# A change to a kernel

A Trainium2 kernel in Tile. Each change is traced through the code before it is run; then its result is given, and at the end why.

## The inputs

From the reference program:

~~~python
kernel_name = 'mk_gps_d1_gnn_r8_bff6d9'
~~~

The reference program's inputs, by name, type and shape:

~~~text
x: float32 [384, 1024]
src: int32 [12288]
dst: int32 [12288]
edge_type_5: int32 [12288]
L0_gnn_edge_type_weights: float32 [4]
L0_gnn_wq: float32 [1024, 1024]
L0_gnn_bq: float32 [1024]
L0_gnn_wk: float32 [1024, 1024]
L0_gnn_bk: float32 [1024]
L0_gnn_wv: float32 [1024, 1024]
L0_gnn_bv: float32 [1024]
L0_gnn_wiq: float32 [1024, 1024]
L0_gnn_biq: float32 [1024]
L0_gnn_wik: float32 [1024, 1024]
L0_gnn_bik: float32 [1024]
L0_gnn_wiv: float32 [1024, 1024]
L0_gnn_biv: float32 [1024]
L0_gnn_wo: float32 [1024, 1024]
L0_gnn_bo: float32 [1024]
L0_mix_Wq: float32 [1024, 1024]
L0_mix_bq: float32 [1024]
L0_mix_Wk: float32 [1024, 1024]
L0_mix_bk: float32 [1024]
L0_mix_Wv: float32 [1024, 1024]
L0_mix_bv: float32 [1024]
L0_mix_Wo: float32 [1024, 1024]
L0_mix_bo: float32 [1024]
L0_ffn_base_W: float32 [1024, 1024]
L0_ffn_base_b: float32 [1024]
L0_ffn_disc_mu: float32 [8, 1024]
L0_ffn_disc_sigma: float32 [8, 1024]
L0_ffn_down_W: float32 [8, 1024, 64]
L0_ffn_down_b: float32 [8, 64]
L0_ffn_up_W: float32 [8, 64, 1024]
L0_ffn_up_b: float32 [8, 1024]
L0_ffn_conv_W: float32 [8, 1024, 1024]
L0_ffn_conv_b: float32 [8, 1024]
~~~

## The kernel

This version passes the check below.

~~~python
from contextlib import ExitStack
import numpy as np
import concourse.bass as bass
import concourse.tile as tile
from concourse import mybir
from concourse.masks import make_identity
F32 = mybir.dt.float32
F32R = mybir.dt.float32r
I32 = mybir.dt.int32
AF = mybir.ActivationFunctionType
ALU = mybir.AluOpType
AX = mybir.AxisListType
PSUM = bass.MemoryType.PSUM
DRAM = bass.MemoryType.DRAM
N = 384
D = 1024
E = 12288
NC = E // 128
H = 16
NE = 8
R = 64
KC = D // 128
TC = N // 128
WAVE = 4
EPS = 1e-5
NOEDGE = -8e30
MATS = ["mix_q", "mix_k", "mix_v", "mix_o", "wv", "wiv", "wq", "wk", "wiq", "wik", "wo", "base"]
BIAS_COLS = ["mix_bq", "mix_bk", "mix_bv", "bv", "bq", "bk", "biq", "bik", "biv"]
def bcast_rows(ap, offset, n, parts=128):
    return bass.AP(tensor=ap.tensor, offset=ap.offset + offset, ap=[[0, parts], [1, n]])
def gps_layer(tc, A, out):
    nc = tc.nc
    stack = ExitStack()
    pool = lambda name, bufs, **kw: stack.enter_context(tc.tile_pool(name=name, bufs=bufs, **kw))
    bc = lambda ap: ap.bitcast(F32)
    main = pool("main", 1)
    wp = pool("wp", 6)
    dram = pool("dram", 1, space=DRAM)
    psA = pool("psA", 2, space=PSUM)
    psS = pool("psS", 2, space=PSUM)
    psT = pool("psT", 2, space=PSUM)
    psO = pool("psO", 2, space=PSUM)
    def bank(p, name):
        return p.tile([128, 512], F32, tag="b", name=name)
    units = []
    for i in range(KC):
        units += [("mix_q", i), ("mix_k", i), ("mix_v", i)]
    units += [("mix_o", k) for k in range(KC)]
    for m in ["wv", "wiv", "wq", "wk"]:
        units += [(m, k) for k in range(KC)]
    for j in range(KC):
        units += [("wiq", j), ("wik", j)]
    units += [("wo", k) for k in range(KC)]
    pos = {u: i for i, u in enumerate(units)}
    ready = {}
    def split(hi, lo, src):
        nc.scalar.copy(hi, src)
        nc.vector.tensor_tensor(lo, src, bc(hi), op=ALU.subtract)
    def load_unit(src, key, pool_=wp, tags=("wh", "wl"), bufs=None):
        raw = wp.tile([128, D], F32, tag="raw", name="raw", bufs=2)
        nc.sync.dma_start(raw, src)
        wh = pool_.tile([128, D], F32R, tag=tags[0], name="wh", bufs=bufs)
        wl = pool_.tile([128, D], F32R, tag=tags[1], name="wl", bufs=bufs)
        split(wh, wl, raw)
        ready[key] = (wh, wl)
    nxt = [0]
    def prefetch(upto):
        while nxt[0] < len(units) and nxt[0] <= upto:
            m, k = units[nxt[0]]
            load_unit(A["W"][MATS.index(m) * KC + k], units[nxt[0]])
            nxt[0] += 1
    def unit(m, k, ahead=4):
        prefetch(pos[(m, k)] + ahead)
        return ready[(m, k)]
    nc.scalar.preload_act_table_set("natural_log_exp_and_others")
    x = main.tile([128, TC, D], F32, name="x")
    for t, e in enumerate([nc.sync, nc.scalar, nc.gpsimd]):
        e.dma_start(x[:, t], A["x"][t * 128:(t + 1) * 128])
    prefetch(1)
    bcol = main.tile([128, len(BIAS_COLS), KC], F32, name="bcol")
    nc.scalar.dma_start(bcol, A["bcol"].rearrange("p (b k) -> p b k", k=KC))
    bias = lambda name, k: bcol[:, BIAS_COLS.index(name), k:k + 1]
    ident = main.tile([128, 128], F32, name="ident")
    make_identity(nc, ident)
    ones_f = main.tile([128, 128], F32, name="ones_f")
    nc.vector.memset(ones_f, 1.0)
    hsum = main.tile([128, 128], F32R, name="hsum")
    nc.vector.tensor_copy(hsum, ones_f)
    for r in range(2):
        nc.vector.tensor_scalar(hsum[r * 64:r * 64 + 64, (1 - r) * 64:(2 - r) * 64],
                                ones_f[r * 64:r * 64 + 64, :64], 0.0, None, op0=ALU.mult)
    eps = main.tile([128, 1], F32, name="eps")
    nc.vector.memset(eps, EPS)
    mask = main.tile([128, TC, N], F32, name="mask")
    xnh = main.tile([128, KC, N], F32R, tag="xoh", name="xnh")
    xnl = main.tile([128, KC, N], F32R, tag="xol", name="xnl")
    def rstd_of(var, sp, tag):
        ln = sp.tile([128, 1], F32, tag="ln" + tag, name="ln")
        nc.scalar.activation(ln, var, AF.Ln, bias=eps, scale=1.0)
        y = sp.tile([128, 1], F32, tag="y" + tag, name="y")
        nc.scalar.activation(y, ln, AF.Exp, scale=-0.5)
        ve = sp.tile([128, 1], F32, tag="ve" + tag, name="ve")
        nc.vector.tensor_scalar(ve, var, EPS, -0.5, op0=ALU.add, op1=ALU.mult)
        z = sp.tile([128, 1], F32, tag="z" + tag, name="z")
        nc.vector.scalar_tensor_tensor(z, y, ve, y, op0=ALU.mult, op1=ALU.mult)
        r = sp.tile([128, 1], F32, tag="r" + tag, name="r")
        nc.vector.scalar_tensor_tensor(r, z, 1.5, y, op0=ALU.add, op1=ALU.mult)
        return r
    def layernorm(src, dst, sp, tag=""):
        st = sp.tile([128, 2, 6], F32, tag="st" + tag, name="st")
        for c in range(2):
            nc.vector.bn_stats(st[:, c], src[:, c * 512:(c + 1) * 512])
        mv = sp.tile([128, 2], F32, tag="mv" + tag, name="mv")
        nc.vector.bn_aggr(mv, st)
        r = rstd_of(mv[:, 1:2], sp, tag)
        nc.vector.tensor_scalar(dst, src, mv[:, 0:1], r, op0=ALU.subtract, op1=ALU.mult)
    def transpose_tile(src, t, hi, lo, each=None):
        for g in range(2):
            pt = bank(psT, "ptx")
            for q in range(4):
                nc.tensor.transpose(pt[:, q * 128:(q + 1) * 128], src[:, (g * 4 + q) * 128:(g * 4 + q + 1) * 128], ident)
            p3 = pt.rearrange("p (q n) -> p q n", q=4)
            hd = hi[:, g * 4:g * 4 + 4, t * 128:(t + 1) * 128]
            nc.scalar.copy(hd, p3)
            nc.vector.tensor_tensor(lo[:, g * 4:g * 4 + 4, t * 128:(t + 1) * 128], p3, bc(hd), op=ALU.subtract)
            if each is not None:
                each(g, t, p3)
    def s_steps(ps, m, i, xh, xl, wide=N):
        wh, wl = unit(m, i)
        wh = wh.rearrange("p (k o) -> p k o", k=KC)
        wl = wl.rearrange("p (k o) -> p k o", k=KC)
        for k in range(KC):
            nc.tensor.matmul(ps[:, :N], lhsT=wh[:, k], rhs=xh[:, k], start=(k == 0), stop=False)
            nc.tensor.matmul(ps[:, :N], lhsT=wh[:, k], rhs=xl[:, k], start=False, stop=False)
            nc.tensor.matmul(ps[:, :N], lhsT=wl[:, k], rhs=xh[:, k], start=False, stop=(k == KC - 1))
            yield
    def drain(gen):
        for _ in gen:
            pass
    def m_step(ps, w, xh, xl, k, t, start, stop):
        wh, wl = w
        ts = slice(t * 128, (t + 1) * 128)
        for hf in range(2):
            hs = slice(hf * 512, (hf + 1) * 512)
            nc.tensor.matmul(ps[hf], lhsT=xh[:, k, ts], rhs=wh[:, hs], start=start, stop=False)
            nc.tensor.matmul(ps[hf], lhsT=xh[:, k, ts], rhs=wl[:, hs], start=False, stop=False)
        for hf in range(2):
            hs = slice(hf * 512, (hf + 1) * 512)
            nc.tensor.matmul(ps[hf], lhsT=xl[:, k, ts], rhs=wh[:, hs], start=False, stop=stop)
    def m_banks():
        return [[bank(p, "pm") for _ in range(2)] for p in (psA, psS, psO)]
    def m_type(m, xh, xl, done, tail=3):
        ps = m_banks()
        for k in range(KC - tail):
            w = unit(m, k)
            for t in range(TC):
                m_step(ps[t], w, xh, xl, k, t, k == 0, False)
            if k % 2 == 0:
                mask_go(1)
        ws = [unit(m, k, ahead=3) for k in range(KC - tail, KC)]
        for t in range(TC):
            for k in range(KC - tail, KC):
                m_step(ps[t], ws[k - KC + tail], xh, xl, k, t, k == 0, k == KC - 1)
            done(t, ps[t])
    def evac_s(ps, name, k, hi, lo):
        nc.scalar.activation(hi, ps[:, :N], AF.Identity, bias=bias(name, k), scale=1.0)
        nc.vector.scalar_tensor_tensor(lo, ps[:, :N], bias(name, k), bc(hi), op0=ALU.add, op1=ALU.subtract)
    table = dram.tile([N * N, 1], F32, name="table")
    mstack = ExitStack()
    mp = mstack.enter_context(tc.tile_pool(name="mp", bufs=2, side="right"))
    def mask_steps():
        ewb = mp.tile([128, 4], F32, name="ewb", bufs=1)
        nc.gpsimd.dma_start(ewb, bcast_rows(A["ew"], 0, 4))
        eT = mp.tile([128, 3, NC], I32, name="eT", bufs=1)
        nc.gpsimd.dma_start(eT, A["eT"].rearrange("p (a c) -> p a c", a=3))
        sp = mp.tile([128, 4, 4], F32, name="sp", bufs=1)
        nc.vector.tensor_scalar(sp[:, 0], ewb, -1.0, None, op0=ALU.mult)
        nc.vector.tensor_tensor(sp[:, 0], sp[:, 0], ewb, op=ALU.min)
        nc.scalar.activation(sp[:, 1], sp[:, 0], AF.Exp)
        nc.scalar.activation(sp[:, 2], sp[:, 1], AF.Ln, bias=1.0, scale=1.0)
        nc.vector.scalar_tensor_tensor(sp[:, 3], ewb, 0.0, sp[:, 2], op0=ALU.max, op1=ALU.add)
        w8 = mp.tile([128, 4], F32, name="w8", bufs=1)
        nc.vector.tensor_scalar(w8, sp[:, 3], 8.0, None, op0=ALU.mult)
        key = mp.tile([128, NC], F32, name="key", bufs=1)
        nc.vector.scalar_tensor_tensor(key, eT[:, 0], float(N), eT[:, 1], op0=ALU.mult, op1=ALU.add)
        typ = mp.tile([128, NC], F32, name="typ", bufs=1)
        nc.vector.tensor_copy(typ, eT[:, 2])
        val = mp.tile([128, NC], F32, name="val", bufs=1)
        tmp = mp.tile([128, NC], F32, name="tmp", bufs=1)
        nc.vector.tensor_scalar(val, typ, 0.0, w8[:, 3:4], op0=ALU.is_le, op1=ALU.mult)
        for t in range(4):
            nc.vector.tensor_scalar(tmp, typ, float(t + 1), w8[:, t:t + 1],
                                    op0=ALU.is_equal if t < 3 else ALU.is_ge, op1=ALU.mult)
            nc.vector.tensor_add(val, val, tmp)
        yield
        init = mp.tile([128, TC * N], F32, name="init", bufs=1)
        nc.gpsimd.memset(init, NOEDGE)
        w3 = mp.tile([128, 1], F32, name="w3", bufs=1)
        nc.vector.tensor_copy(w3, w8[:, 3:4])
        nc.gpsimd.dma_start(table.rearrange("(p m) o -> p (m o)", p=128), init)
        for t in range(TC):
            diag = bass.AP(tensor=table.tensor, offset=table.offset + t * 128 * (N + 1), ap=[[N + 1, 128], [1, 1]])
            nc.gpsimd.dma_start(diag, w3)
        up = mp.tile([128, WAVE * 128], F32, name="up", bufs=1)
        nc.gpsimd.memset(up, 1.0)
        nc.gpsimd.affine_select(up[:, :128], up[:, :128], pattern=[[1, 128]], base=0, channel_multiplier=-1,
                                compare_op=ALU.is_gt, fill=0.0)
        yield
        dep = mybir.DependencyInfo(mybir.DependencyClass.Sync, mybir.DependencyReason.DATA)
        dup = mp.tile([128, NC], F32, name="dup", bufs=1)
        idx = mp.tile([128, NC], I32, name="idx", bufs=1)
        prev = []
        for wv in range(NC // WAVE):
            gs = slice(wv * WAVE, (wv + 1) * WAVE)
            rs = mp.tile([128, 2, WAVE * 128], I32, name="rs")
            for i, n in enumerate(["src", "dst"]):
                nc.sync.dma_start(rs[:, i], bcast_rows(A[n], wv * WAVE * 128, WAVE * 128))
            rk = mp.tile([128, WAVE * 128], F32, name="rk", bufs=1)
            nc.vector.scalar_tensor_tensor(rk, rs[:, 0], float(N), rs[:, 1], op0=ALU.mult, op1=ALU.add)
            junk = mp.tile([128, WAVE * 128], F32, name="junk", bufs=1)
            for c in range(WAVE):
                L = (WAVE - c) * 128
                g = wv * WAVE + c
                nc.vector.scalar_tensor_tensor(junk[:, :L], rk[:, c * 128:], key[:, g:g + 1], up[:, :L],
                                               op0=ALU.is_equal, op1=ALU.mult, accum_out=dup[:, g:g + 1])
            nc.vector.scalar_tensor_tensor(idx[:, gs], dup[:, gs], float(N * N), key[:, gs], op0=ALU.mult, op1=ALU.add)
            cur = []
            for c in range(WAVE):
                g = wv * WAVE + c
                dma = nc.gpsimd.indirect_dma_start(
                    out=table, out_offset=bass.IndirectOffsetOnAxis(ap=idx[:, g:g + 1], axis=0),
                    in_=val[:, g:g + 1], in_offset=None, bounds_check=N * N - 1, oob_is_err=False)
                for o in cur:
                    tc.declare_no_dep(dma.ins, o.ins, reason="one wave writes each cell at most once")
                for o in prev:
                    tc.add_manual_dep(dma.ins, o.ins.name, dep, reason="a later edge wins")
                cur.append(dma)
            prev = cur
            yield
        rd = nc.gpsimd.dma_start(mask, table.rearrange("(t p m) o -> p t (m o)", p=128, t=TC))
        for o in prev:
            tc.add_manual_dep(rd.ins, o.ins.name, dep, reason="the last edges are in")
        yield
    masker = mask_steps()
    def mask_go(n=1):
        for _ in range(n):
            next(masker, None)
    with tc.tile_pool(name="early", bufs=2) as ep:
        xn = ep.tile([128, TC, D], F32, name="xn", bufs=1)
        for t in range(TC):
            layernorm(x[:, t], xn[:, t], ep)
        for t in range(TC):
            transpose_tile(xn[:, t], t, xnh, xnl)
        prefetch(4)
        brow = ep.tile([128, 2, D], F32, name="brow", bufs=1)
        for i in range(2):
            nc.gpsimd.dma_start(brow[:, i], bcast_rows(A["brow"], i * D, D))
        mask_go(2)
        for i in range(2):
            for t in range(TC):
                nc.gpsimd.tensor_tensor(x[:, t], x[:, t], brow[:, i], op=ALU.add)
        mh = main.tile([128, KC, N], F32R, tag="qh", name="mh")
        ml = main.tile([128, KC, N], F32R, tag="ql", name="ml")
        for i in range(KC):
            sq = []
            for m in "qk":
                ps = bank(psA, "ps")
                drain(s_steps(ps, "mix_" + m, i, xnh, xnl))
                s = ep.tile([128, N], F32, tag="sq" + m, name="sq")
                nc.scalar.activation(s, ps[:, :N], AF.Square, bias=bias("mix_b" + m, i), scale=1.0)
                sq.append(s)
            s2 = ep.tile([128, N], F32, name="s2")
            nc.vector.tensor_tensor(s2, sq[0], sq[1], op=ALU.add)
            ex = ep.tile([128, N], F32, name="ex")
            nc.scalar.activation(ex, s2, AF.Exp, scale=-0.5)
            eh = ep.tile([128, N], F32R, name="eh")
            nc.vector.tensor_copy(eh, ex)
            el = ep.tile([128, N], F32R, name="el")
            nc.vector.tensor_tensor(el, ex, bc(eh), op=ALU.subtract)
            pv = bank(psS, "pv")
            drain(s_steps(pv, "mix_v", i, xnh, xnl))
            pc = bank(psO, "pc")
            nc.tensor.matmul(pc[:, :N], lhsT=hsum, rhs=eh, start=True, stop=False)
            nc.tensor.matmul(pc[:, :N], lhsT=hsum, rhs=el, start=False, stop=True)
            vb = ep.tile([128, N], F32, name="vb")
            nc.scalar.activation(vb, pv[:, :N], AF.Identity, bias=bias("mix_bv", i), scale=1.0)
            cv = ep.tile([128, N], F32, name="cv")
            nc.vector.tensor_tensor(cv, vb, pc[:, :N], op=ALU.mult)
            split(mh[:, i], ml[:, i], cv)
            mask_go(1)
        def done_mix(t, ps):
            for hf in range(2):
                xs = x[:, t, hf * 512:(hf + 1) * 512]
                nc.vector.tensor_tensor(xs, ps[hf], xs, op=ALU.add)
        m_type("mix_o", mh, ml, done_mix)
    vstack = ExitStack()
    vk = vstack.enter_context(tc.tile_pool(name="vk", bufs=1))
    vh = vk.tile([128, KC, N], F32R, tag="vh", name="vh")
    vl = vk.tile([128, KC, N], F32R, tag="vl", name="vl")
    vst = vk.tile([128, TC, H, 128], F32R, name="vst")
    def proj(m, b, hi, lo):
        for i in range(KC):
            ps = bank(psA, "ps")
            drain(s_steps(ps, m, i, xnh, xnl))
            evac_s(ps, b, i, hi[:, i], lo[:, i])
            mask_go(1)
    proj("wv", "bv", vh, vl)
    def done_v(t, ps):
        for hf in range(2):
            p3 = ps[hf].rearrange("p (h d) -> p h d", d=64)
            hd = vst[:, t, hf * 8:(hf + 1) * 8, 0:64]
            nc.scalar.copy(hd, p3)
            nc.vector.tensor_tensor(vst[:, t, hf * 8:(hf + 1) * 8, 64:128], p3, bc(hd), op=ALU.subtract)
    m_type("wiv", vh, vl, done_v)
    qh = main.tile([128, KC, N], F32R, tag="qh", name="qh")
    ql = main.tile([128, KC, N], F32R, tag="ql", name="ql")
    proj("wq", "bq", qh, ql)
    kh = vk.tile([128, KC, N], F32R, tag="vh", name="kh")
    kl = vk.tile([128, KC, N], F32R, tag="vl", name="kl")
    proj("wk", "bk", kh, kl)
    mask_go(NC)
    mstack.close()
    oh = main.tile([128, KC, N], F32R, tag="xoh", name="oh")
    ol = main.tile([128, KC, N], F32R, tag="xol", name="ol")
    astack = ExitStack()
    ap = astack.enter_context(tc.tile_pool(name="ap", bufs=2, side="right"))
    def head_steps(h, q2, k2, ot):
        r = slice(64 * (h % 2), 64 * (h % 2) + 64)
        o = slice(64 - 64 * (h % 2), 128 - 64 * (h % 2))
        nm = ap.tile([128, TC], F32, name="nm")
        sm = ap.tile([128, TC], F32, name="sm")
        rc = ap.tile([128, TC], F32, name="rc")
        pn = []
        for n in range(TC):
            ns = slice(n * 128, (n + 1) * 128)
            ps = bank(psS, "psc")
            for i, (a, b) in enumerate([(0, 0), (0, 1), (1, 0)]):
                nc.tensor.matmul(ps[:, :N], lhsT=q2[a][r, ns], rhs=k2[b][r], start=(i == 0), stop=(i == 2))
            p = ap.tile([128, N], F32, tag="p", name="p", bufs=6)
            nc.vector.tensor_tensor_reduce(out=p, in0=ps[:, :N], in1=mask[:, n], scale=-0.125, scalar=3e38,
                                           op0=ALU.add, op1=ALU.min, accum_out=nm[:, n:n + 1])
            nc.scalar.activation(p, p, AF.Exp, bias=nm[:, n:n + 1], scale=-1.0, accum_out=sm[:, n:n + 1])
            nc.vector.reciprocal(rc[:, n:n + 1], sm[:, n:n + 1])
            nc.vector.tensor_scalar(p, p, rc[:, n:n + 1], None, op0=ALU.mult)
            pn.append(p)
            yield
        yield "softmax"
        pT = []
        for mt in range(TC):
            pt = bank(psT, "pt")
            for n in range(TC):
                nc.tensor.transpose(pt[:, n * 128:(n + 1) * 128], pn[n][:, mt * 128:(mt + 1) * 128], ident)
            ph = ap.tile([128, N], F32R, tag="ph", name="ph", bufs=3)
            nc.scalar.copy(ph, pt[:, :N])
            pl = ap.tile([128, N], F32R, tag="pl", name="pl", bufs=4)
            nc.vector.tensor_tensor(pl, pt[:, :N], bc(ph), op=ALU.subtract)
            pT.append((ph, pl))
            yield
        yield "transposed"
        po = bank(psO, "po")
        for mt in range(TC):
            for i in range(2):
                nc.tensor.matmul(po[:, :N], lhsT=vst[:, mt, h], rhs=pT[mt][i], start=(mt == 0 and i == 0),
                                 stop=(mt == TC - 1 and i == 1))
            yield
        bt = ap.tile([128, N], F32, name="bt")
        nc.scalar.copy(bt[r], po[o, :N])
        nc.vector.scalar_tensor_tensor(ot[r], po[r, :N], bias("biv", h // 2)[r], bt[r], op0=ALU.add, op1=ALU.add)
        yield "done"
    def until(gen, stop):
        for s in gen:
            if s == stop:
                return
    def mix_gens(a, b, na=1, nb=1):
        la = lb = True
        while la or lb:
            for _ in range(na):
                if la:
                    s = next(a, "end")
                    la = s is None
            for _ in range(nb):
                if lb:
                    s = next(b, "end")
                    lb = s is None
    def chain(*gens):
        for g in gens:
            yield from g
    def part(gen):
        for s in gen:
            if s is not None:
                return
            yield
    def qk_tiles(m):
        return [ap.tile([128, N], F32R, tag=m + s, name=m + s) for s in "hl"]
    def attention_stages(j, q2, k2):
        ot = ap.tile([128, N], F32, name="ot", bufs=1)
        a = head_steps(2 * j, q2, k2, ot)
        b = head_steps(2 * j + 1, q2, k2, ot)
        def first():
            yield from part(a)
        def second():
            yield from part(b)
            yield from part(a)
            yield from part(a)
        def third():
            yield from part(b)
            yield from part(b)
        def finish():
            split(oh[:, j], ol[:, j], ot)
        return first, second, third, finish
    prev = None
    for j in range(KC):
        q2 = qk_tiles("q")
        k2 = qk_tiles("k")
        for m, dst, bn, src in (("wiq", q2, "biq", (qh, ql)), ("wik", k2, "bik", (kh, kl))):
            ps = bank(psA, "ps")
            mm = s_steps(ps, m, j, *src)
            if prev is None:
                drain(mm)
            elif m == "wiq":
                mix_gens(prev[0](), mm, 1, 2)
            else:
                mix_gens(prev[1](), mm, 1, 1)
                drain(prev[2]())
            evac_s(ps, bn, j, dst[0], dst[1])
        if prev is not None:
            prev[3]()
        prev = attention_stages(j, q2, k2)
    EARLY = 5
    pw = [[bank(psA, "pm") for _ in range(2)]]
    def wo_early():
        for k in range(EARLY):
            m_step(pw[0], unit("wo", k), oh, ol, k, 0, k == 0, False)
            yield
    we = wo_early()
    mix_gens(prev[0](), part(we), 1, 1)
    drain(prev[1]())
    drain(we)
    drain(prev[2]())
    prev[3]()
    pw += [[bank(p, "pm") for _ in range(2)] for p in (psS, psO)]
    for k in range(EARLY):
        for t in (1, 2):
            m_step(pw[t], ready[("wo", k)], oh, ol, k, t, k == 0, False)
    astack.close()
    vstack.close()
    lp = pool("lp", 1)
    x2h = main.tile([128, KC, N], F32R, tag="qh", name="x2h")
    x2l = main.tile([128, KC, N], F32R, tag="ql", name="x2l")
    ds8 = lp.tile([128, 2, NE, KC], F32, name="ds8")
    nc.gpsimd.dma_start(ds8, A["disc"].rearrange("p (a e k) -> p a e k", a=2, e=NE))
    iv = lp.tile([128, NE, KC], F32, name="iv")
    nc.vector.tensor_tensor(iv, ds8[:, 1], ds8[:, 1], op=ALU.mult)
    nc.vector.reciprocal(iv, iv)
    mi = lp.tile([128, NE, KC], F32, name="mi")
    nc.vector.tensor_tensor(mi, ds8[:, 0], iv, op=ALU.mult)
    mmi = lp.tile([128, NE, KC], F32, name="mmi")
    nc.vector.tensor_tensor(mmi, ds8[:, 0], mi, op=ALU.mult)
    iota = lp.tile([128, NE], F32, name="iota")
    for e in range(NE):
        nc.gpsimd.memset(iota[:, e:e + 1], float(e))
    baseb = lp.tile([65, D], F32, name="baseb")
    nc.gpsimd.dma_start(baseb[64:65], A["brow"][2:3])
    sums = lp.tile([128, 2, TC, KC], F32, name="sums")
    def stats(g, t, p3):
        nc.vector.tensor_reduce(sums[:, 0, t, g * 4:g * 4 + 4], p3, axis=AX.X, op=ALU.add)
        s = lp.tile([128, 4, 128], F32, name="sqx", bufs=2)
        nc.scalar.activation(s, p3, AF.Square)
        nc.vector.tensor_reduce(sums[:, 1, t, g * 4:g * 4 + 4], s, axis=AX.X, op=ALU.add)
    def done_wo(t, ps):
        for hf in range(2):
            xs = x[:, t, hf * 512:(hf + 1) * 512]
            nc.vector.tensor_tensor(xs, ps[hf], xs, op=ALU.add)
        xn2 = lp.tile([128, D], F32, name="xn2", bufs=2)
        layernorm(x[:, t], xn2, lp)
        transpose_tile(xn2, t, x2h, x2l, stats)
    for t in range(TC):
        for k in range(EARLY, KC):
            m_step(pw[t], unit("wo", k), oh, ol, k, t, False, k == KC - 1)
        done_wo(t, pw[t])
    m12 = lp.tile([128, 2, KC], F32, name="m12")
    nc.vector.tensor_tensor(m12, sums[:, :, 0], sums[:, :, 1], op=ALU.add)
    nc.vector.tensor_tensor(m12, m12, sums[:, :, 2], op=ALU.add)
    nc.vector.tensor_scalar(m12[:, 0], m12[:, 0], -2.0 / N, None, op0=ALU.mult)
    nc.vector.tensor_scalar(m12[:, 1], m12[:, 1], 1.0 / N, None, op0=ALU.mult)
    t1 = lp.tile([128, NE, KC], F32, name="t1")
    t2 = lp.tile([128, NE, KC], F32, name="t2")
    nc.vector.tensor_tensor(t1, mi, m12[:, 0:1].broadcast_to([128, NE, KC]), op=ALU.mult)
    nc.vector.tensor_tensor(t2, iv, m12[:, 1:2].broadcast_to([128, NE, KC]), op=ALU.mult)
    nc.vector.tensor_tensor(t1, t1, t2, op=ALU.add)
    nc.vector.tensor_tensor(t1, t1, mmi, op=ALU.add)
    le = lp.tile([128, NE], F32, name="le")
    nc.vector.tensor_reduce(le, t1, axis=AX.X, op=ALU.add)
    pls = bank(psT, "pls")
    nc.tensor.matmul(pls[:, :NE], lhsT=ones_f, rhs=le, start=True, stop=True)
    loss = lp.tile([128, NE], F32, name="loss")
    nc.vector.tensor_scalar(loss, pls[:, :NE], 1.0 / D, None, op0=ALU.mult)
    lmin = lp.tile([128, 1], F32, name="lmin")
    nc.vector.tensor_reduce(lmin, loss, axis=AX.X, op=ALU.min)
    cand = lp.tile([128, NE], F32, name="cand")
    nc.vector.tensor_scalar(cand, loss, lmin, float(NE), op0=ALU.is_gt, op1=ALU.mult)
    nc.vector.tensor_tensor(cand, cand, iota, op=ALU.add)
    ef = lp.tile([128, 1], F32, name="ef")
    nc.vector.tensor_reduce(ef, cand, axis=AX.X, op=ALU.min)
    ei = lp.tile([128, 1], I32, name="ei")
    nc.vector.tensor_copy(ei, ef)
    ex_reg = nc.sync.value_load(ei[0:1, 0:1], min_val=0, max_val=NE - 1)
    pick = lambda a: a[bass.ds(ex_reg, 1)]
    for k in range(KC):
        load_unit(A["W"][MATS.index("base") * KC + k], ("base", k), *((wp,) if k < 5 else (lp, ("bh", "bl"), 3)))
    pb = m_banks()
    def base(t):
        for k in range(KC):
            m_step(pb[t], ready[("base", k)], x2h, x2l, k, t, k == 0, False)
    base(0)
    base(1)
    dn = lp.tile([128, KC, R], F32, name="dn")
    nc.sync.dma_start(dn, pick(A["down"]).rearrange("o p (k r) -> p (o k) r", k=KC))
    dbv = lp.tile([R, 1], F32, name="dbv")
    nc.sync.dma_start(dbv, pick(A["downb"]).rearrange("o r u -> (o r) u"))
    dh = lp.tile([128, KC, R], F32R, name="dh")
    dl = lp.tile([128, KC, R], F32R, name="dl")
    split(dh, dl, dn)
    un = lp.tile([128, KC, R + 1], F32, name="un")
    nc.sync.dma_start(un, pick(A["up"]).rearrange("o p (k r) -> p (o k) r", k=KC))
    uh = lp.tile([128, KC, R + 1], F32R, name="uh")
    ul = lp.tile([128, KC, R + 1], F32R, name="ul")
    split(uh, ul, un)
    cb = lp.tile([65, D], F32, name="cb")
    nc.gpsimd.memset(cb[0:64], 0.0)
    nc.sync.dma_start(cb[64:65], pick(A["convb"]))
    nc.vector.tensor_tensor(cb[64:65], cb[64:65], baseb[64:65], op=ALU.add)
    hps = bank(psT, "hps")
    for k in range(KC):
        nc.tensor.matmul(hps[:R, :N], lhsT=dh[:, k], rhs=x2h[:, k], start=(k == 0), stop=False)
        nc.tensor.matmul(hps[:R, :N], lhsT=dh[:, k], rhs=x2l[:, k], start=False, stop=False)
        nc.tensor.matmul(hps[:R, :N], lhsT=dl[:, k], rhs=x2h[:, k], start=False, stop=(k == KC - 1))
    hr = lp.tile([R, N], F32, name="hr")
    nc.scalar.activation(hr, hps[:R, :N], AF.Relu, bias=dbv, scale=1.0)
    hh = lp.tile([R + 1, N], F32R, name="hh")
    hl = lp.tile([R + 1, N], F32R, name="hl")
    nc.vector.tensor_copy(hh[R:R + 1], ones_f[R:R + 1, 0:1].broadcast_to([1, N]))
    nc.vector.tensor_scalar(hl[R:R + 1], bc(hh[R:R + 1]), 0.0, None, op0=ALU.mult)
    split(hh[:R], hl[:R], hr)
    base(2)
    pM = [bank(psT, "pM") for _ in range(2)]
    for k in range(KC):
        load_unit(pick(A["conv"])[:, k * 128:(k + 1) * 128].rearrange("o p d -> (o p) d"), ("conv", k))
        ch, cl = ready[("conv", k)]
        for i, (a, b) in enumerate([(uh, ch), (uh, cl), (ul, ch)]):
            for hf in range(2):
                nc.tensor.matmul(pM[hf][:R + 1], lhsT=a[:, k], rhs=b[:, hf * 512:(hf + 1) * 512],
                                 start=(k == 0 and i == 0), stop=(k == KC - 1 and i == 2))
    mm = lp.tile([R + 1, D], F32, name="mm")
    Mh = lp.tile([R + 1, D], F32R, name="Mh")
    Ml = lp.tile([R + 1, D], F32R, name="Ml")
    for hf in range(2):
        hs = slice(hf * 512, (hf + 1) * 512)
        nc.vector.tensor_tensor(mm[:, hs], pM[hf][:R + 1], cb[:, hs], op=ALU.add)
        split(Mh[:, hs], Ml[:, hs], mm[:, hs])
    for t in range(TC):
        ts = slice(t * 128, (t + 1) * 128)
        ot = lp.tile([128, D], F32, name="ot", bufs=2)
        for hf in range(2):
            hs = slice(hf * 512, (hf + 1) * 512)
            for i, (a, b) in enumerate([(hh, Mh), (hh, Ml), (hl, Mh)]):
                nc.tensor.matmul(pb[t][hf], lhsT=a[:, ts], rhs=b[:, hs], start=False, stop=(i == 2))
            nc.vector.tensor_tensor(ot[:, hs], pb[t][hf], x[:, t, hs], op=ALU.add)
            nc.sync.dma_start(out[ts, hs], ot[:, hs])
    stack.close()
def _rows(w):
    return w.reshape(KC * 128, D)
def _layouts(i):
    s = lambda w: w.reshape(KC, 128, KC, 128).transpose(2, 1, 0, 3)
    g = lambda n: np.asarray(i[n])
    mats = {
        "mix_q": s(g("L0_mix_Wq")), "mix_k": s(g("L0_mix_Wk")), "mix_v": s(g("L0_mix_Wv")), "mix_o": g("L0_mix_Wo"),
        "wv": s(g("L0_gnn_wv").T), "wiv": g("L0_gnn_wiv").T, "wq": s(g("L0_gnn_wq").T), "wk": s(g("L0_gnn_wk").T),
        "wiq": s(g("L0_gnn_wiq").T), "wik": s(g("L0_gnn_wik").T), "wo": g("L0_gnn_wo").T,
        "base": g("L0_ffn_base_W").T,
    }
    W = np.concatenate([np.ascontiguousarray(mats[m]).reshape(KC, 128, D) for m in MATS])
    names = ["L0_" + ("mix_" + b[4:] if b.startswith("mix_") else "gnn_" + b) for b in BIAS_COLS]
    bcol = np.stack([g(n).reshape(KC, 128) for n in names]).transpose(2, 0, 1).reshape(128, -1)
    brow = np.stack([g("L0_mix_bo"), g("L0_gnn_bo"), g("L0_ffn_base_b")])
    col = lambda n: g(n).reshape(NC, 128).T
    eT = np.concatenate([col("src"), col("dst"), col("edge_type_5")], axis=1)
    disc = np.stack([g("L0_ffn_disc_mu"), g("L0_ffn_disc_sigma")]).reshape(2, NE, KC, 128).transpose(3, 0, 1, 2)
    down = g("L0_ffn_down_W").reshape(NE, KC, 128, R).transpose(0, 2, 1, 3).reshape(NE, 128, KC * R)
    up = np.concatenate([g("L0_ffn_up_W"), g("L0_ffn_up_b")[:, None]], axis=1)
    up = up.reshape(NE, R + 1, KC, 128).transpose(0, 3, 2, 1).reshape(NE, 128, KC * (R + 1))
    conv = g("L0_ffn_conv_W").transpose(0, 2, 1)
    return {
        "x": g("x"), "src": g("src"), "dst": g("dst"), "eT": eT, "ew": g("L0_gnn_edge_type_weights"), "W": W,
        "bcol": bcol, "brow": brow, "disc": disc.reshape(128, -1), "down": down,
        "downb": g("L0_ffn_down_b").reshape(NE, R, 1), "up": up, "conv": conv, "convb": g("L0_ffn_conv_b"),
    }
def kernel(**inputs):
    import concourse.bacc as bacc
    from concourse.bass_utils import run_bass_kernel_spmd
    arrays = {"in_" + n: np.ascontiguousarray(a) for n, a in _layouts(inputs).items()}
    nc = bacc.Bacc("TRN2", target_bir_lowering=False, num_devices=1)
    aps = {n[3:]: nc.dram_tensor(n, a.shape, mybir.dt.from_np(a.dtype), kind="ExternalInput").ap()
           for n, a in arrays.items()}
    out = nc.dram_tensor("out", (N, D), F32, kind="ExternalOutput").ap()
    with tile.TileContext(nc) as tc:
        gps_layer(tc, aps, out)
    r = run_bass_kernel_spmd(nc, [arrays], core_ids=[0])
    return r.results[0]["out"]
~~~

## The check

Each version is built for the chip and then run in the instruction-level simulator with its race detector on. The run must end, and the outputs must be finite and agree with the reference within bounds. A version can fail by a data race, a semaphore race, a deadlock, NaN or inf, wrong values, a read of memory that it has not written, or a refusal by the build. The simulator fills memory that was never written with NaN and refuses most reads of bytes that still belong to an earlier tile. Tile gives a tile its slot at its first write; tiles of one tag take their slots in the order in which the code first writes them, while other ready work may be reordered; a deadlock over slots is found when the kernel is built.

## Change 1, to the kernel above

~~~diff
--- before.py
+++ after.py
@@ -12,6 +12,7 @@
 AX = mybir.AxisListType
 PSUM = bass.MemoryType.PSUM
 DRAM = bass.MemoryType.DRAM
+ORDERED = {mybir.EngineType.PE, mybir.EngineType.DVE, mybir.EngineType.Activation}
 N = 384
 D = 1024
 E = 12288
@@ -31,6 +32,7 @@
 def gps_layer(tc, A, out):
     nc = tc.nc
     stack = ExitStack()
+    stack.enter_context(tc.manual_schedule(engines=ORDERED))
     pool = lambda name, bufs, **kw: stack.enter_context(tc.tile_pool(name=name, bufs=bufs, **kw))
     bc = lambda ap: ap.bitcast(F32)
     main = pool("main", 1)
@@ -69,8 +71,8 @@
             m, k = units[nxt[0]]
             load_unit(A["W"][MATS.index(m) * KC + k], units[nxt[0]])
             nxt[0] += 1
-    def unit(m, k, ahead=4):
-        prefetch(pos[(m, k)] + ahead)
+    def unit(m, k, ahead=4, cap=None):
+        prefetch(min(pos[(m, k)] + ahead, pos[cap] if cap else len(units)))
         return ready[(m, k)]
     nc.scalar.preload_act_table_set("natural_log_exp_and_others")
     x = main.tile([128, TC, D], F32, name="x")
@@ -430,7 +432,7 @@
     pw = [[bank(psA, "pm") for _ in range(2)]]
     def wo_early():
         for k in range(EARLY):
-            m_step(pw[0], unit("wo", k), oh, ol, k, 0, k == 0, False)
+            m_step(pw[0], unit("wo", k, cap=("wo", EARLY)), oh, ol, k, 0, k == 0, False)
             yield
     we = wo_early()
     mix_gens(prev[0](), part(we), 1, 1)
@@ -442,6 +444,8 @@
     for k in range(EARLY):
         for t in (1, 2):
             m_step(pw[t], ready[("wo", k)], oh, ol, k, t, k == 0, False)
+        if k < 2:
+            prefetch(pos[("wo", EARLY + 1 + k)])
     astack.close()
     vstack.close()
     lp = pool("lp", 1)
~~~

### Trace

1. The diff, hunk by hunk:
 - `ORDERED` names PE, DVE and Activation.
 - `stack.enter_context(tc.manual_schedule(engines=ORDERED))` is entered before all pools. It fixes these engines to code order.
 - `unit` gains `cap`, bounding `prefetch`. It touches wp tags `raw` (2 slots), `wh` and `wl` (6 each).
 - `wo_early` passes `cap=("wo", EARLY)`, which is wo5.
 - In the loop for t=1,2, `prefetch(pos[("wo", EARLY + 1 + k)])` follows k=0 and k=1, loading wo6 and wo7.

2. What the ordering can break. With ACT, DVE and PE in code order, a first write that needs an occupied slot blocks its engine until the old tile's readers finish. If such a reader comes later in the code, and PE must pass something behind the block, there is a cycle. The test for every tag is whether the displaced tile's last reader is emitted before the displacing write.

3. wh/wl in the mix phase. `prefetch(4)` fills units 0..4. `unit(mix_k,0)` loads 5; `unit(mix_v,0)` loads 6 into the slot of unit 0, already drained. In general p+4 displaces p-2. That also holds for `proj` and for wiq/wik, where `s_steps` runs `unit` on its first `next`, after the preceding generator ended.

4. `m_type`. k=4 loads m8 over m2, already used for all three t. The tail uses `ahead=3`: its last load is m10 over m4, whose readers are emitted. Tail units 5..7 plus 8..10 fill exactly six slots.

5. wo. After `unit(wik,7)` the loads reach wo3. k=0 loads wo4 over wiq7 and k=1 loads wo5 over wik7, both drained. For k=2..4, `min` gives pos(wo5), so nothing is loaded. Would wo6 displace wo0 before t=1,2 read it? The cap prevents that. Later, k=0 emits both matmul groups and then loads wo6 over wo0; k=1 does the same with wo7 over wo1. The last t loop finds wo5..wo7 ready beside wo2..wo4, and `nxt` has reached `len(units)`. With `cap=None` the bound is `len(units)`, and the while test stops there.

6. base and conv. base0..4 take wp slots after every wo reader has been emitted; base5..7 take the three `bh`/`bl` slots. conv0 uses the remaining slot and conv1 displaces base0. `base(2)`, its last reader, precedes the conv loop. conv7 displaces conv1, used in its own trip.

7. raw. The sync DMA waits for the ACT copy and DVE subtract two loads earlier, both earlier in code.

8. PSUM: four pools of two banks. Each `psc`, `pt` and `po` has its reader directly after its writer in its generator, and each `ps` is read after its generator has ended. `pw[0]` takes psA after wik7's `evac_s`. psS and psO go to `pw[1]` and `pw[2]` only after `prev[3]()`. During early wo, heads use psS, psT and psO, not psA. For pM, hps was read by the Relu before, and the psT predecessors are finished.

9. Attention tags. `p` has 6 slots: heads a and b hold three each, and the next pair starts after `drain(prev[2]())`. `ph` has 3: a's three are consumed by its po matmuls before b's transposes. `q2`/`k2` have 2, for j-1 and j. `ot` has 1: `prev[3]()` reads it before the next pair writes. `nm`, `sm` and `rc` have two each for two heads. No later reader is displaced.

10. Single-slot shared tags. mh → qh → x2h on tag `qh`: `mix_o` reads precede the wq evacuation, and wiq reads precede the LN transposes. xnh → oh: the wk projection precedes the first `finish`. vh → kh: wiv precedes wk. `wo_early` reads `oh[:, 0..4]`, and finishes through j=6 are already emitted.

11. Mask chain. DVE waits on `eT` and `rs` DMAs; the latter wait only on earlier DVE readers through two slots. Scatters on gpsimd read idx and val written earlier. By `mask_go(NC)` the mask load has been emitted, before attention reads it, and `mstack.close()` follows. `ap` may wait for those scatters, but they need no later ACT, DVE or PE work. `ei`, read by `value_load`, likewise depends only on earlier work.

12. Values and space. Each bank keeps its k order, its `start` on k=0 and its stop; no new tile or operand appears. Whether the builder's context has further conditions is not printed. Nothing printed contradicts its use, including `stack.close()` leaving it last.

13. Weighing. The riskiest new access is the ACT/DVE write of wo6 into wo0's slot. The cap and the placement after `m_step` for t=1,2 close it. All displaced tiles have earlier readers, so no cycle appears. The forecast is a pass.

Verdict before the run: it passes the check (chance of passing: 88 in 100).

### Result

The version passed the check.

## Why change 1 passed

A near version deadlocked:

~~~text
DeadlockException: Deadlock detected!
Tile pt_4571 (needed by I-4572, InstMatmult from kernel.py::354) is waiting for a slot of tag 'b' of pool 'psT' (bufs=2); all of that tag's slots are held by pt_4555, pt_4563.
Tile wh_4497 (needed by I-4499, InstTensorCopy from kernel.py::59) is waiting for a slot of tag 'wh' (without tag= or offset=, a tile's tag is its name) of pool 'wp' (bufs=6); all of that tag's slots are held by wh_4056, wh_4119, wh_4257, wh_4320, wh_4455, wh_4476.
Tile psc_4546 (needed by I-4547, InstMatmult from kernel.py::340) is waiting for a slot of tag 'b' of pool 'psS' (bufs=2); all of that tag's slots are held by psc_4528, psc_4537.
[cut]
~~~

From that version to this one:

~~~diff
--- before.py
+++ after.py
@@ -13,5 +13,5 @@
 PSUM = bass.MemoryType.PSUM
 DRAM = bass.MemoryType.DRAM
-ORDERED = {mybir.EngineType.DVE}
+ORDERED = {mybir.EngineType.PE, mybir.EngineType.DVE, mybir.EngineType.Activation}
 N = 384
 D = 1024
@@ -72,6 +72,6 @@
             load_unit(A["W"][MATS.index(m) * KC + k], units[nxt[0]])
             nxt[0] += 1
-    def unit(m, k, ahead=4):
-        prefetch(pos[(m, k)] + ahead)
+    def unit(m, k, ahead=4, cap=None):
+        prefetch(min(pos[(m, k)] + ahead, pos[cap] if cap else len(units)))
         return ready[(m, k)]
     nc.scalar.preload_act_table_set("natural_log_exp_and_others")
@@ -433,5 +433,5 @@
     def wo_early():
         for k in range(EARLY):
-            m_step(pw[0], unit("wo", k), oh, ol, k, 0, k == 0, False)
+            m_step(pw[0], unit("wo", k, cap=("wo", EARLY)), oh, ol, k, 0, k == 0, False)
             yield
     we = wo_early()
@@ -445,4 +445,6 @@
         for t in (1, 2):
             m_step(pw[t], ready[("wo", k)], oh, ol, k, t, k == 0, False)
+        if k < 2:
+            prefetch(pos[("wo", EARLY + 1 + k)])
     astack.close()
     vstack.close()
~~~

The place most likely to break is the early `wo` work. With four units ahead, `unit("wo", 2)` would load wo6 into wo0's slot, while `m_step(pw[t], ready[("wo", k)], ...)` for t = 1 and 2 still has to read wo0 and comes later in the code.

The near version does this. Its six `wh` holders fit wo0 to wo5, loaded in turn at wiq6, wik6, wiq7, wik7, wo0 and wo1. The waiting `wh_4497` then fits wo6 (the mapping is by load order). Its ACT copy cannot start, so the DVE subtract of the same `split` cannot either. DVE is ordered there, so the softmax and transpose evacuations behind it stop. Their psS and psT banks stay held, as the `psc_4546` and `pt_4571` lines show. The last readers of wo0 need psS and psO banks after that attention work, which closes the cycle.

`cap=("wo", EARLY)` stops the load at wo5, which displaces only wik7. `prefetch(pos[("wo", EARLY + 1 + k)])` loads wo6 and wo7 after both groups that read wo0 and wo1.

The kernel before the change had the same early load but no ordered engine, so DVE work could pass the blocked subtract. The rule comes from the check's slot statement and the message: on an ordered engine, a displaced tile's last reader must not depend on later work there.

On a chip. No chip run of this version is shown, and a pass in the simulator leaves that open.

The trace in hindsight. The forecast was right. Step 5 decided it: it asked whether wo6 would displace wo0 before t = 1 and 2 read it, and closed that with the cap and the two later prefetches. The recount agrees: wo4 over wiq7, wo5 over wik7, m8 over m2, m10 over m4, conv1 over base0, conv7 over conv1. Step 12 left the conditions of `manual_schedule` open, since they are not printed; the pass settles that the build accepts it with these three engines. Step 9 passes over `pl` and `bt` without a count; the pass shows no slot deadlock there.

To carry over. When engines are fixed to code order, check each prefetch that runs ahead through a rotating tag: every reader of the tile it displaces must come earlier in the code, or neither be nor depend on work behind the displacing write on an ordered engine, including readers in a second loop that reuses the same weights for other row tiles.
